# A change to a kernel

A Trainium2 kernel in raw Bass. Each change is traced through the code before it is run; then its result is given, and at the end why.

## The inputs

From the reference program:

~~~python
kernel_name = 'mk_decoder_preln_d2_seqx_r4_8e0d24'
~~~

The reference program's inputs, by name, type and shape:

~~~text
x: float32 [16, 256, 256]
ctx_1024: float32 [16, 256, 256]
L0_attn_ln1_w: float32 [256]
L0_attn_mu_r: float32 [256]
L0_attn_mu_k: float32 [256]
L0_attn_mu_v: float32 [256]
L0_attn_mu_w: float32 [256]
L0_attn_mu_g: float32 [256]
L0_attn_Wr: float32 [256, 256]
L0_attn_Wk: float32 [256, 256]
L0_attn_Wv: float32 [256, 256]
L0_attn_Wg: float32 [256, 256]
L0_attn_Wo: float32 [256, 256]
L0_attn_w0: float32 [256]
L0_attn_wA: float32 [256, 64]
L0_attn_wB: float32 [64, 256]
L0_attn_u: float32 [16, 16]
L0_attn_gn_w: float32 [16, 16]
L0_attn_gn_b: float32 [16, 16]
L0_attn_ln2_w: float32 [256]
L0_attn_ffn_w1: float32 [256, 1024]
L0_attn_ffn_w2: float32 [1024, 256]
L0_xattn_ln_gamma: float32 [256]
L0_xattn_ln_beta: float32 [256]
L0_xattn_w_q: float32 [256, 1024]
L0_xattn_w_kv: float32 [256, 2048]
L0_xattn_w_out: float32 [1024, 256]
L0_xattn_b_out: float32 [256]
L0_xattn_gate: float32 [1]
L0_ffn_clip_x: float32 [1]
L0_ffn_clip_down: float32 [1]
L0_ffn_w_gate: float32 [704, 256]
L0_ffn_w_up: float32 [704, 256]
L0_ffn_w_down: float32 [256, 704]
L1_attn_A_log: float32 [16]
L1_attn_B: float32 [16, 256]
L1_attn_C: float32 [256, 16]
L1_attn_D: float32 [256]
L1_attn_W_delta: float32 [256, 256]
L1_attn_b_delta: float32 [256]
L1_xattn_W: float32 [256, 256]
L1_xattn_b: float32 [256]
L1_ffn_weight_q: int8 [256, 256]
L1_ffn_weight_scale: float32 [256]
L1_ffn_bias: float32 [256]
~~~

## The kernel

This version passes the check below. Parts that the changes do not touch are left out, as marked.

~~~python
from contextlib import ExitStack
import concourse.bass as bass
from concourse import mybir
F32 = mybir.dt.float32
BF16 = mybir.dt.bfloat16
ALU = mybir.AluOpType
ACT = mybir.ActivationFunctionType
AX = mybir.AxisListType.X
P = 128
ROUND = 12582912.0
EPS_LN = 1e-5
EPS_RMS = 1e-6
EPS_GN = 1e-5
def later(b, n=1):
    return not isinstance(b, int) or b >= n
# ... lines 16 to 18 left out
    def __init__(self, sem, per=1):
        self.sem, self.per = sem, per
    def at(self, b, n=None):
        return self.sem, b * self.per + (self.per if n is None else n)
# ... lines 23 to 28 left out
    def tile(self, use):
        return self.banks[self.place[use][0]]
    def full_sem(self, use):
        return self.full[self.place[use][0]]
    def free_sem(self, use):
        return self.free[self.place[use][0]]
    def filled(self, use, b):
        k, i = self.place[use]
        return self.full[k], b * self.count[k] + i + 1
    def emptied(self, use, b):
        k, i = self.place[use]
        return self.free[k], b * self.count[k] + i + 1
# ... lines 41 to 47 left out
        self.eng, self.sem, self.total, self.base, self.n = eng, sem, 0, 0, 0
# ... lines 49 to 52 left out
    def loop(self, i, first, last):
        self.start()
        self.base = i * self.taken + (self.total - first * self.taken)
        self.rounds = last - first + 1
# ... lines 57 to 66 left out
    def link(self, ins):
        self.mark(ins)
        self.wait()
# ... lines 70 to 80 left out
    def ring(self, name, n, uses):
        return Ring([self.bank(f"{name}{k}") for k in range(n)],
                    [self.sem(f"{name}{k}_full") for k in range(n)],
                    [self.sem(f"{name}{k}_free") for k in range(n)], uses)
def one(t, b):
    return t[b:b + 1] if isinstance(b, int) else t[bass.ds(b, 1)]
def rows_of(t, b):
    return one(t, b).rearrange("o (k p) d -> p (o k) d", p=P)
# ... lines 89 to 93 left out
def pass_a(nc, w, x_d, ctx_d, x2_d, y2_d, v_d, amax_col):
    B, T, D = x_d.shape
# ... lines 96 to 101 left out
    XH = INNER // DH
    C = D // P
    TT = T // P
    HP = P // DK
    FC = FF // P
    IC = INNER // P
    HG = 4
    with ExitStack() as ctx:
        m = Core(nc, ctx, "a")
        sb, sem, flag = m.sb, m.sem, m.flag
# ... lines 112 to 120 left out
        cols = sb("cols", [P, 11, C])
# ... lines 122 to 157 left out
        cx, cxT = sb("cx", [P, TT, D]), sb("cxT", [P, C, T])
        xqT, xkT = sb("xqT", [P, IC, T]), sb("xkT", [P, IC, T])
        xv = sb("xv", [P, TT, INNER])
        ex = [sb(f"ex{k}", [P, TT, T]) for k in range(2)]
        exT = [sb(f"exT{k}", [P, TT, T]) for k in range(2)]
        nmax, esum, erec = (sb(n, [P, XH, TT]) for n in ("nmax", "esum", "erec"))
        xoT = xqT
        x2, y2 = sb("x2", [P, TT, D]), sb("y2", [P, TT, D])
# ... lines 166 to 168 left out
        O = m.ring("O", 1, ["o", "oR"])
# ... lines 170 to 172 left out
        S = m.ring("S", 2, [f"s{n}" for n in range(XH)])
# ... lines 174 to 182 left out
        x_in, xq_in, cx_in = flag("x_in", 16), flag("xq_in", 16), flag("cx_in", 16)
        v_out = flag("v_out", 16)
        vb_in = [flag(f"vb_in{f}", 16) for f in range(C)]
        out_done = flag("out_done", 32)
# ... lines 187 to 281 left out
            def power(flag_in, flag_out, b, n, dst, src):
                pool.wait_ge(*flag_in.at(b, n))
                pool.tensor_tensor(dst, src, mhalf[:, 0:TT], ALU.pow).then_inc(flag_out.sem, 1)
# ... lines 285 to 349 left out
            def evacuate(ring, use, b, dst, scale=1.0):
                act.wait_ge(*ring.filled(use, b))
                act.activation(dst, ring.tile(use)[:], ACT.Copy, scale=scale).then_inc(ring.free_sem(use), 1)
# ... lines 353 to 474 left out
        def _(dve):
            steps = Chain(dve, dve_step)
            link = steps.link
            def stats(src, st_, mv_):
                for t in range(TT):
                    ins = dve.bn_stats(st_[:, t, :], src[:, t, :])
                steps.mark(ins)
                steps.wait()
                dve.memset(wait_pad[:], 0.0)
                for t in range(TT):
                    ins = dve.bn_aggr(mv_[:, t, :], st_[:, t, :])
                link(ins)
            def normalise(dst, src, mv_, rs):
                for t in range(TT):
                    ins = dve.tensor_scalar(dst[:, t, :], src[:, t, :], mv_[:, t, 0:1], rs[:, t:t + 1],
                                            ALU.subtract, ALU.mult)
                return ins
# ... lines 492 to 572 left out
            def ffn(a):
                dve.wait_ge(*A.filled("z", a))
                ins = dve.tensor_tensor(z[:], z[:], A.tile("z")[:].rearrange("p (t d) -> p t d", t=TT), ALU.add)
                ins.then_inc(A.free_sem("z"), 1)
# ... lines 577 to 580 left out
                dve.tensor_scalar(qvar[:], qvar[:], EPS_RMS, None, ALU.add).then_inc(var_q.sem, 1)
# ... lines 582 to 585 left out
            def cross_norm(a):
# ... lines 587 to 589 left out
                ins.then_inc(A.free_sem("y"), 1)
# ... lines 591 to 595 left out
                normalise(hz, xq, qmv, qrstd).then_inc(xn_done.sem, 1)
            def head_max(a, n):
                dve.wait_ge(*S.filled(f"s{n}", a))
                dve.tensor_reduce(nmax[:, n, :], S.tile(f"s{n}")[:].rearrange("p (t k) -> p t k", t=TT), AX, ALU.max,
                                  negate=True).then_inc(nmax_done.sem, 1)
# ... lines 601 to 603 left out
            def head_scale(a, n):
                steps.wait()
# ... lines 606 to 609 left out
            def last_norm(a):
                dve.wait_ge(*A.filled("x2", a))
                dve.wait_ge(*xz_done.at(a))
                if later(a):
                    dve.wait_ge(*out_done.at(a - 1))
                ins = dve.tensor_tensor(x2[:], A.tile("x2")[:].rearrange("p (t d) -> p t d", t=TT), z[:], ALU.add)
                ins.then_inc(A.free_sem("x2"), 1)
                dve.wait_ge(*A.emptied("x2", a))
                stats(x2, qst, qmv)
                dve.tensor_scalar(qvar[:], qmv[:, :, 1], EPS_LN, None, ALU.add).then_inc(var_q.sem, 1)
# ... lines 620 to 709 left out
        def _(pe):
            def claim(ring, use, b):
                if not ring.first(use, b):
                    pe.wait_ge(*ring.clear(use, b))
            def turn(ring, use, b, src):
                claim(ring, use, b)
                for f in range(C):
                    for t in range(TT):
                        ins = pe.transpose(ring.tile(use)[:, f * T + t * P:f * T + (t + 1) * P],
                                           src[:, t, f * P:(f + 1) * P], ident[:])
                ins.then_inc(ring.full_sem(use), 1)
            def to_cols(ring, use, b, weight, act_cols, halves=C, first=0):
                claim(ring, use, b)
                for k in range(halves):
                    for kc in range(C):
                        ins = pe.matmul(ring.tile(use)[:, k * T:(k + 1) * T],
                                        lhsT=weight[:, kc, (first + k) * P:(first + k + 1) * P],
                                        rhs=act_cols[:, kc, :], start=kc == 0, stop=kc == C - 1)
                ins.then_inc(ring.full_sem(use), 1)
            def to_rows(ring, use, b, act_cols, weight, chunks):
                claim(ring, use, b)
                for t in range(TT):
                    for kc in range(chunks):
                        ins = pe.matmul(ring.tile(use)[:, t * D:(t + 1) * D], lhsT=act_cols[:, kc, t * P:(t + 1) * P],
                                        rhs=weight[:, kc, :], start=kc == 0, stop=kc == chunks - 1)
                ins.then_inc(ring.full_sem(use), 1)
# ... lines 736 to 769 left out
            def outputs(b, f):
# ... lines 771 to 774 left out
                dst = O.tile("o")[:, f * T:(f + 1) * T]
# ... lines 776 to 786 left out
            def turn_context(a):
                pe.wait_ge(*cx_in.at(a))
                turn(A, "cxT", a, cx)
            def context_keys(a, n):
                if n == 0:
                    pe.wait_ge(*A.emptied("cxT", a))
# ... lines 793 to 840 left out
            def weigh(a, n):
# ... lines 842 to 852 left out
                if r == HG - 1:
                    ins.then_inc(V.full_sem(f"pv{q}"), 1)
            def out_cross(a):
                claim(A, "x2", a)
                for t in range(TT):
                    for kc in range(IC):
                        if t == 0 and kc == IC - 2:
                            pe.wait_ge(*V.emptied(f"pv{XH // HG - 1}", a))
                        ins = pe.matmul(A.tile("x2")[:, t * D:(t + 1) * D], lhsT=xoT[:, kc, t * P:(t + 1) * P],
                                        rhs=wout[:, kc, :], start=kc == 0, stop=kc == IC - 1)
                ins.then_inc(A.full_sem("x2"), 1)
# ... lines 864 to 917 left out
def pass_bc(nc, w, ctx_d, x2_d, y2_d, y2_max, out_d):
    B, T, D = ctx_d.shape
    IM = w["L0_ffn_w_gate"].shape[0]
    NS = w["L1_attn_A_log"].shape[0]
    C = D // P
    TT = T // P
    IC = -(-IM // P)
    IL = IM - (IC - 1) * P
    PAIRS = B // 2
    TP = 2 * T
    rows_in = [P] * (IC - 1) + [IL]
    with ExitStack() as ctx:
# ... lines 930 to 934 left out
        wdT = sb("wdT", [P, IC, D], BF16)
        gs, us, ds = sb("gs", [P, IC]), sb("us", [P, IC]), sb("ds", [P, C])
        wdeltaT, wxT = sb("wdeltaT", [P, C, D]), sb("wxT", [P, C, D])
        bT, cT = sb("bT", [P, C, NS]), sb("cT", [NS, D])
        wqT = sb("wqT", [P, C, D], BF16)
        a_mean, one_mean = sb("a_mean", [P, NS]), sb("one_mean", [P, NS])
        cols = sb("cols", [P, 2 * C])
        dvec, wscale, bias, dsrow = (sb(n, [P, D]) for n in ("dvec", "wscale", "bias", "dsrow"))
        ident, identb = sb("ident", [P, P]), sb("identb", [P, P], BF16)
        mhalf = sb("mhalf", [P, TT])
        clip, sig, scale, inv = (sb(n, [P, 2]) for n in ("clip", "sig", "scale", "inv"))
        gmax = sb("gmax", [P, 2])
        with ExitStack() as ctx2:
            m2 = Core(nc, ctx2, "w")
# ... lines 949 to 961 left out
            loaded, cleared, made = m2.sem("loaded"), m2.sem("cleared"), m2.sem("made")
            zeroed = m2.sem("zeroed")
            quantised, bf_ident, scales_done = m2.sem("quantised"), m2.sem("bf_ident"), m2.sem("scales_done")
            max_done, exp_done, clip_exp = m2.sem("max_done"), m2.sem("exp_done"), m2.sem("clip_exp")
            diag_done = m2.sem("diag_done")
            step = m2.sem("step")
            W = m2.ring("W", 4, [f"g{i}" for i in range(IC)] + [f"u{i}" for i in range(IC)]
# ... lines 969 to 989 left out
            def _(pool):
                make_identity(pool, ident, zeroed, made)
                pool.memset(mhalf[:], -0.5).then_inc(made, 1)
                pool.memset(one_mean[:], 1.0 / D).then_inc(made, 1)
                pool.memset(ones[:], 1.0).then_inc(made, 1)
                pool.wait_ge(made, 4)
                pool.partition_all_reduce(gmax[:, 0:1], y2_max[:], P, bass.bass_isa.ReduceOp.max).then_inc(max_done, 1)
            @block.scalar
            def _(act):
                act.wait_ge(loaded, N_LOADED)
                act.activation(a_mean[:], alog[:], ACT.Exp).then_inc(exp_done, 1)
                act.activation(sig[:], clip[:], ACT.Exp, scale=-1.0).then_inc(clip_exp, 1)
                def evacuate(use, dst, src):
                    act.wait_ge(*W.filled(use, 0))
                    act.activation(dst, src, ACT.Copy).then_inc(W.free_sem(use), 1)
# ... lines 1005 to 1008 left out
                for i, n in enumerate(rows_in):
                    evacuate(f"d{i}", wdT[0:n, i, :], W.tile(f"d{i}")[:].bitcast(BF16)[0:n, 0:D])
                evacuate("wq", wqT[:].rearrange("p c n -> p (c n)"), W.tile("wq")[:].bitcast(BF16)[:, 0:C * D])
                evacuate("delta", wdeltaT[:].rearrange("p c n -> p (c n)"), W.tile("delta")[:])
                evacuate("wx", wxT[:].rearrange("p c n -> p (c n)"), W.tile("wx")[:])
                evacuate("b", bT[:].rearrange("p c n -> p (c n)"), W.tile("b")[:, 0:C * NS])
                evacuate("c", cT[:], W.tile("c")[0:NS, 0:D])
                evacuate("vec", cols[:], W.tile("vec")[:, 0:2 * C])
                evacuate("dsrow", dsrow[:], W.tile("dsrow")[:, 0:D])
            @block.vector
            def _(dve):
                steps = Chain(dve, step)
# ... lines 1021 to 1026 left out
                dve.tensor_copy(identb[:], ident[:]).then_inc(bf_ident, 1)
# ... lines 1028 to 1031 left out
                for r, q, s, i in ((wg_r, wg_q, gs, ginv), (wu_r, wu_q, us, uinv), (wd_r, wd_q, ds, dinv)):
# ... lines 1033 to 1040 left out
                    dve.tensor_scalar(q[:], r[:], -ROUND, None, ALU.add).then_inc(quantised, 1)
# ... lines 1042 to 1050 left out
                dve.wait_ge(max_done, 1)
# ... lines 1052 to 1056 left out
            def _(pe):
                def claim(use):
                    if not W.first(use, 0):
                        pe.wait_ge(*W.clear(use, 0))
# ... lines 1061 to 1100 left out
                    ins = pe.matmul(W.tile("dsrow")[:, f * P:(f + 1) * P], lhsT=ones[:], rhs=dsdiag[:, f, :],
                                    start=True, stop=True)
                ins.then_inc(W.full_sem("dsrow"), 1)
        with ExitStack() as ctx2:
            m2 = Core(nc, ctx2, "b")
            y = m2.sb("y", [P, 2 * TT, D])
            yq = m2.sb("yq", [P, 2 * TT, D], BF16)
            yqT = m2.sb("yqT", [P, C, TP], BF16)
            silu = [m2.sb(f"silu{k}", [P, TP]) for k in range(2)]
            pmax, wait_pad = m2.sb("pmax", [P, 1]), m2.sb("wait_pad", [P, 1])
# ... lines 1111 to 1113 left out
            y_in, yf_done, yq_done = m2.flag("y_in", 16), m2.flag("yf_done"), m2.flag("yq_done")
            step, max_ready, max_done = m2.sem("step"), m2.sem("max_ready"), m2.sem("max_done")
            block = ctx2.enter_context(nc.Block())
            @block.sync
            def _(sp):
                def load(g):
                    if later(g):
                        sp.wait_ge(*yq_done.at(g - 1))
# ... lines 1122 to 1127 left out
            def _(act):
                def pair(g):
                    if later(g):
                        act.wait_ge(*U.filled(f"u{IC - 1}", g - 1))
                    act.wait_ge(*Tq.filled("yq", g))
                    act.activation(yqT[:].rearrange("p c t -> p (c t)"), Tq.tile("yq")[:].bitcast(BF16), ACT.Copy
                                   ).then_inc(Tq.free_sem("yq"), 1)
                    for i, n in enumerate(rows_in):
# ... lines 1136 to 1140 left out
                        act.activation(silu[i % 2][0:n, :], G.tile(f"g{i}")[0:n, :], ACT.Silu, scale=gs[0:n, i:i + 1]
                                       ).then_inc(G.free_sem(f"g{i}"), 1)
# ... lines 1143 to 1146 left out
            def _(dve):
                steps = Chain(dve, step)
                link = steps.link
                def quantise(g):
                    dve.wait_ge(*y_in.at(g))
                    link(dve.tensor_scalar(y[:], y[:], inv[:, 0:1], ROUND, ALU.mult, ALU.add))
                    link(dve.tensor_scalar(y[:], y[:], ROUND + 127.0, ROUND - 128.0, ALU.min, ALU.max))
                    if later(g):
                        dve.wait_ge(*Tq.filled("yq", g - 1))
                    dve.tensor_scalar(yq[:], y[:], -ROUND, None, ALU.add).then_inc(yq_done.sem, 1)
                def at(g, n):
                    return slice(g * n, (g + 1) * n) if isinstance(g, int) else bass.ds(g * n, n)
                def hidden(g):
                    for i, n in enumerate(rows_in):
                        dve.wait_ge(*U.filled(f"u{i}", g))
                        dve.wait_ge(*G.emptied(f"g{i}", g))
                        dve.scalar_tensor_tensor(hid[0:n, i, at(g, TP)], U.tile(f"u{i}")[0:n, :], us[0:n, i:i + 1],
                                                 silu[i % 2][0:n, :], ALU.mult, ALU.mult
                                                 ).then_inc(U.free_sem(f"u{i}"), 1)
                def largest(g):
# ... lines 1167 to 1169 left out
                    link(dve.tensor_reduce(pmax[:], hid[:, :, at(g, TP)], mybir.AxisListType.XY, ALU.max,
                                           apply_absolute_value=True))
# ... lines 1172 to 1183 left out
                dve.wait_ge(max_done, 1)
                link(dve.tensor_tensor(scale[:, 1:2], sig[:, 1:2], gmax[:, 1:2], ALU.mult))
                link(dve.reciprocal(inv[:, 1:2], scale[:, 1:2]))
                link(dve.tensor_scalar(dsrow[:], dsrow[:], scale[:, 1:2], None, ALU.mult))
            @block.gpsimd
            def _(pool):
                pool.wait_ge(max_ready, 1)
                pool.partition_all_reduce(gmax[:, 1:2], hid_max[:], P, bass.bass_isa.ReduceOp.max).then_inc(max_done, 1)
            @block.tensor
            def _(pe):
                def claim(ring, use, b):
                    if not ring.first(use, b):
                        pe.wait_ge(*ring.clear(use, b))
                def pair(g):
                    pe.wait_ge(*yq_done.at(g))
                    claim(Tq, "yq", g)
                    t = Tq.tile("yq")[:].bitcast(BF16)
                    for f in range(C):
                        for k in range(2 * TT):
                            ins = pe.transpose(t[:, f * TP + k * P:f * TP + (k + 1) * P], yq[:, k, f * P:(f + 1) * P],
                                               identb[:])
                    ins.then_inc(Tq.full_sem("yq"), 1)
                    pe.wait_ge(*Tq.emptied("yq", g))
                    for i, n in enumerate(rows_in):
                        for ring, use, wt in ((G, f"g{i}", wgT), (U, f"u{i}", wuT)):
                            claim(ring, use, g)
                            for kc in range(C):
                                ins = pe.matmul(ring.tile(use)[0:n, :], lhsT=wt[:, kc, i * P:i * P + n],
                                                rhs=yqT[:, kc, :], start=kc == 0, stop=kc == C - 1)
                            ins.then_inc(ring.full_sem(use), 1)
                pair(0)
                with pe.Fori(1, PAIRS) as g:
                    pair(g)
        with ExitStack() as ctx2:
            m2 = Core(nc, ctx2, "d")
            sb2, flag = m2.sb, m2.flag
            x2, x3, x4, x5 = (sb2(n, [P, TT, D]) for n in ("x2", "x3", "x4", "x5"))
            hr, hq = sb2("hr", [P, IC, T]), sb2("hq", [P, IC, T], BF16)
            y1, y2, y3, res, dy = (sb2(n, [P, TT, D]) for n in ("y1", "y2", "y3", "res", "dy"))
            y1T, y2T, qT, pT = (sb2(n, [P, C, T]) for n in ("y1T", "y2T", "qT", "pT"))
            za, zr = sb2("za", [P, C, T]), sb2("zr", [P, C, T])
            dA, dlt, dbx, hs = (sb2(n, [NS, T]) for n in ("dA", "dlt", "dbx", "hs"))
            cx, cxT = sb2("cx", [P, TT, D]), sb2("cxT", [P, C, T])
            ex = sb2("ex", [P, TT, T])
            nmax, esum, erec = (sb2(n, [P, TT]) for n in ("nmax", "esum", "erec"))
            yq, yqT = sb2("yq", [P, TT, D], BF16), sb2("yqT", [P, C, T], BF16)
            ymax, yscale, yinv = (sb2(n, [P, TT]) for n in ("ymax", "yscale", "yinv"))
            o6, rb = sb2("o6", [P, TT, D]), sb2("rb", [P, TT, D])
            st = [sb2(f"st{k}", [P, TT, 6]) for k in range(3)]
            mv = [sb2(f"mv{k}", [P, TT, 2]) for k in range(3)]
# ... lines 1234 to 1240 stand in the diff
            var_done = [flag(f"var_done{k}") for k in range(3)]
            rstd_done = [flag(f"rstd_done{k}") for k in range(3)]
            hr_done, hq_done, x3_done, y1_done = flag("hr_done"), flag("hq_done"), flag("x3_done"), flag("y1_done")
            zl_done, sp_done = flag("zl_done"), flag("sp_done")
            dA_done, hs_done, dy_done, r_done = flag("dA_done"), flag("hs_done"), flag("dy_done"), flag("r_done")
            n2_done, max_done, ex_done = flag("n2_done"), flag("max_done"), flag("ex_done")
            yq_done, rb_done, o6_done = flag("yq_done"), flag("rb_done"), flag("o6_done")
# ... lines 1248 to 1280 stand in the diff
            def _(pool):
# ... lines 1282 to 1308 stand in the diff
                steps = Chain(act, astep)
                def evacuate(ring, use, b, dst, cast=False):
# ... lines 1311 to 1363 stand in the diff
                steps = Chain(dve, step)
                link = steps.link
                def stats(k, src):
                    for t in range(TT):
                        ins = dve.bn_stats(st[k][:, t, :], src[:, t, :])
                    link(ins)
                    dve.memset(wait_pad[:], 0.0)
                    for t in range(TT):
                        ins = dve.bn_aggr(mv[k][:, t, :], st[k][:, t, :])
                    link(ins)
                    dve.tensor_scalar(var[k][:], mv[k][:, :, 1], EPS_LN, None, ALU.add).then_inc(var_done[k].sem, 1)
                def normalise(k, b, dst, src):
                    dve.wait_ge(*rstd_done[k].at(b))
                    for t in range(TT):
                        ins = dve.tensor_scalar(dst[:, t, :], src[:, t, :], mv[k][:, t, 0:1], rstd[k][:, t:t + 1],
                                                ALU.subtract, ALU.mult)
# ... lines 1380 to 1404 stand in the diff
                    dve.tensor_tensor(dbx[:], R1.tile("bx")[0:NS, 0:T], dlt[:], ALU.mult
                                      ).then_inc(R1.free_sem("bx"), 1)
                    dve.wait_ge(*R1.emptied("bx", b))
# ... lines 1408 to 1475 stand in the diff
                def claim(ring, use, b):
                    if not ring.first(use, b):
                        pe.wait_ge(*ring.clear(use, b))
                def turn(ring, use, b, src, idn=ident, cast=False):
                    claim(ring, use, b)
                    t_ = ring.tile(use)[:].bitcast(BF16) if cast else ring.tile(use)[:]
                    for f in range(C):
                        for t in range(TT):
                            ins = pe.transpose(t_[:, f * T + t * P:f * T + (t + 1) * P],
                                               src[:, t, f * P:(f + 1) * P], idn[:])
                    ins.then_inc(ring.full_sem(use), 1)
                def to_cols(ring, use, b, weight, act_cols):
                    claim(ring, use, b)
                    for k in range(C):
                        for kc in range(C):
                            ins = pe.matmul(ring.tile(use)[:, k * T:(k + 1) * T],
                                            lhsT=weight[:, kc, k * P:(k + 1) * P],
                                            rhs=act_cols[:, kc, :], start=kc == 0, stop=kc == C - 1)
                    ins.then_inc(ring.full_sem(use), 1)
                def to_rows(ring, use, b, act_cols, weight, ks):
                    claim(ring, use, b)
                    for t in range(TT):
                        for kc, n in enumerate(ks):
                            ins = pe.matmul(ring.tile(use)[:, t * D:(t + 1) * D],
                                            lhsT=act_cols[0:n, kc, t * P:(t + 1) * P], rhs=weight[0:n, kc, :],
                                            start=kc == 0, stop=kc == len(ks) - 1)
                    ins.then_inc(ring.full_sem(use), 1)
                def small(ring, use, b, parts):
                    claim(ring, use, b)
                    for k, (lhs, cols_) in enumerate(parts):
                        for kc in range(C):
# ... lines 1507 to 1554 stand in the diff
    B, T, D = x_d.shape
    x2_d = nc.dram_tensor("x2_scratch", (B, T, D), F32).ap()
    y2_d = nc.dram_tensor("y2_scratch", (B, T, D), F32).ap()
    v_d = nc.dram_tensor("v_scratch", (B, D, T), F32).ap()
    with nc.sbuf_tensor("y2_max", [P, 1], F32) as y2_max:
        pass_a(nc, w, x_d, ctx_d, x2_d, y2_d, v_d, y2_max)
        pass_bc(nc, w, ctx_d, x2_d, y2_d, y2_max, out)
def kernel(**inputs):
    import numpy as np
    import concourse.bacc as bacc
    from concourse import mybir as _mybir
    from concourse.bass_utils import run_bass_kernel_spmd
    nc = bacc.Bacc("TRN2", target_bir_lowering=False, num_devices=1)
    arrays, aps = {}, {}
    for name, value in inputs.items():
        a = np.ascontiguousarray(value)
        if a.dtype == np.int8:
# ... lines 1572 to 1578 left out
~~~

## The check

Each version is built for the chip and then run in the instruction-level simulator with its race detector on. The run must end, and the outputs must be finite and agree with the reference within bounds. A version can fail by a data race, a semaphore race, a deadlock, NaN or inf, wrong values, a read of memory that it has not written, or a refusal by the build. The simulator fills memory that was never written with NaN and refuses most reads of bytes that still belong to an earlier tile.

## Change 1, to the kernel above

~~~diff
--- before.py
+++ after.py
@@ -1234,7 +1234,8 @@
             var = [sb2(f"var{k}", [P, TT]) for k in range(3)]
             rstd = [sb2(f"rstd{k}", [P, TT]) for k in range(3)]
             wait_pad = sb2("wait_pad", [P, 1])
-            R1 = m2.ring("R1", 3, ["down", "y1T", "z", "bx", "dd", "yo"])
+            R0 = m2.ring("R0", 1, ["down", "y1T"])
+            R1 = m2.ring("R1", 2, ["z", "bx", "dd", "yo"])
             R2 = m2.ring("R2", 3, ["cxT", "y2T", "q", "s", "pT", "pv"])
             R3 = m2.ring("R3", 2, ["yqT", "out"])
             x2_in, cx_in, out_done = flag("x2_in", 16), flag("cx_in", 16), flag("out_done", 16)
@@ -1248,33 +1249,35 @@
             step, astep = m2.sem("step"), m2.sem("astep")
             block = ctx2.enter_context(nc.Block())
             def rounds(eng, body, steps=None):
-                body(0, None, None)
-                body(1, 0, None)
+                body(0, None, None, None)
+                body(1, 0, None, None)
+                body(2, 1, 0, None)
                 if steps:
                     steps.start()
-                body(2, 1, 0)
-                with eng.Fori(3, B) as b:
+                body(3, 2, 1, 0)
+                with eng.Fori(4, B) as a:
                     if steps:
-                        steps.loop(b, 3, B - 1)
-                    body(b, b - 1, b - 2)
+                        steps.loop(a, 4, B - 1)
+                    body(a, a - 1, a - 2, a - 3)
                     if steps:
                         steps.end_loop()
-                body(None, B - 1, B - 2)
-                body(None, None, B - 1)
+                body(None, B - 1, B - 2, B - 3)
+                body(None, None, B - 1, B - 2)
+                body(None, None, None, B - 1)
             @block.sync
             def _(sp):
-                def body(b1, b2, b3):
-                    if b1 is not None:
-                        if later(b1):
-                            sp.wait_ge(*x3_done.at(b1 - 1))
-                        sp.dma_start(x2[:], rows_of(x2_d, b1)).then_inc(x2_in.sem, 16)
-                    if b2 is not None:
-                        if later(b2):
-                            sp.wait_ge(*R2.filled("pv", b2 - 1))
-                        sp.dma_start(cx[:], rows_of(ctx_d, b2)).then_inc(cx_in.sem, 16)
-                    if b3 is not None:
-                        sp.wait_ge(*o6_done.at(b3))
-                        sp.dma_start(rows_of(out_d, b3), o6[:]).then_inc(out_done.sem, 16)
+                def body(a, b, c, d):
+                    if a is not None:
+                        if later(a):
+                            sp.wait_ge(*x3_done.at(a - 1))
+                        sp.dma_start(x2[:], rows_of(x2_d, a)).then_inc(x2_in.sem, 16)
+                    if c is not None:
+                        if later(c):
+                            sp.wait_ge(*R2.filled("pv", c - 1))
+                        sp.dma_start(cx[:], rows_of(ctx_d, c)).then_inc(cx_in.sem, 16)
+                    if d is not None:
+                        sp.wait_ge(*o6_done.at(d))
+                        sp.dma_start(rows_of(out_d, d), o6[:]).then_inc(out_done.sem, 16)
                 rounds(sp, body)
                 sp.wait_ge(*out_done.at(B - 1))
             @block.gpsimd
@@ -1282,27 +1285,31 @@
                 def power(k, b):
                     pool.wait_ge(*var_done[k].at(b))
                     pool.tensor_tensor(rstd[k][:], var[k][:], mhalf[:], ALU.pow).then_inc(rstd_done[k].sem, 1)
-                def body(b1, b2, b3):
-                    if b3 is not None:
-                        power(2, b3)
-                        if later(b3):
-                            pool.wait_ge(*o6_done.at(b3 - 1))
+                def body(a, b, c, d):
+                    if b is not None:
+                        pool.wait_ge(*y1_done.at(b))
+                        pool.tensor_tensor(dy[:], y1[:], dvec[:].unsqueeze(1).to_broadcast([P, TT, D]), ALU.mult
+                                           ).then_inc(dy_done.sem, 1)
+                        pool.wait_ge(*dy_done.at(b))
+                        if later(b):
+                            pool.wait_ge(*R1.emptied("yo", b - 1))
+                        pool.tensor_tensor(res[:], x3[:], dy[:], ALU.add).then_inc(r_done.sem, 1)
+                    if d is not None:
+                        pool.wait_ge(*R2.emptied("pv", d))
+                        if later(d):
+                            pool.wait_ge(*o6_done.at(d - 1))
                         pool.tensor_tensor(rb[:], x5[:], bias[:].unsqueeze(1).to_broadcast([P, TT, D]), ALU.add
                                            ).then_inc(rb_done.sem, 1)
-                    if b2 is not None:
-                        power(1, b2)
-                    if b1 is not None:
-                        power(0, b1)
-                        pool.wait_ge(*y1_done.at(b1))
-                        pool.tensor_tensor(dy[:], y1[:], dvec[:].unsqueeze(1).to_broadcast([P, TT, D]), ALU.mult
-                                           ).then_inc(dy_done.sem, 1)
-                        pool.wait_ge(*dy_done.at(b1))
-                        if later(b1):
-                            pool.wait_ge(*R1.emptied("yo", b1 - 1))
-                        pool.tensor_tensor(res[:], x3[:], dy[:], ALU.add).then_inc(r_done.sem, 1)
-                        pool.wait_ge(*zl_done.at(b1))
-                        pool.wait_ge(*R1.emptied("z", b1))
+                    if b is not None:
+                        pool.wait_ge(*zl_done.at(b))
+                        pool.wait_ge(*R1.emptied("z", b))
                         pool.tensor_tensor(za[:], za[:], zr[:], ALU.add).then_inc(sp_done.sem, 1)
+                    if a is not None:
+                        power(0, a)
+                    if b is not None:
+                        power(1, b)
+                    if c is not None:
+                        power(2, c)
                 rounds(pool, body)
             @block.scalar
             def _(act):
@@ -1311,53 +1318,52 @@
                     act.wait_ge(*ring.filled(use, b))
                     src = ring.tile(use)[:].bitcast(BF16)[:, 0:C * T] if cast else ring.tile(use)[:]
                     act.activation(dst[:].rearrange("p c t -> p (c t)"), src, ACT.Copy).then_inc(ring.free_sem(use), 1)
-                def soft_plus(b):
-                    act.wait_ge(*R1.filled("z", b))
-                    if later(b):
-                        act.wait_ge(*R1.filled("dd", b - 1))
+                def z_parts(b, dst, func):
                     for f in range(C):
-                        act.activation(za[:, f, :], R1.tile("z")[:, f * T:(f + 1) * T], ACT.Abs,
-                                       bias=cols[:, f:f + 1])
-                    for f in range(C):
-                        ins = act.activation(zr[:, f, :], R1.tile("z")[:, f * T:(f + 1) * T], ACT.Relu,
+                        ins = act.activation(dst[:, f, :], R1.tile("z")[:, f * T:(f + 1) * T], func,
                                              bias=cols[:, f:f + 1])
-                    ins.then_inc(R1.free_sem("z"), 1)
-                    act.wait_ge(*R1.emptied("z", b))
-                    steps.link(act.activation(za[:], za[:], ACT.Exp, scale=-1.0))
-                    act.activation(za[:], za[:], ACT.Ln, bias=1.0).then_inc(zl_done.sem, 1)
+                    return ins
                 def decay(b):
                     act.wait_ge(*R1.filled("dd", b))
                     if later(b):
                         act.wait_ge(*hs_done.at(b - 1))
                     act.activation(dA[:], R1.tile("dd")[0:NS, 0:T], ACT.Exp)
                     act.activation(dlt[:], R1.tile("dd")[0:NS, T:2 * T], ACT.Copy).then_inc(R1.free_sem("dd"), 1)
-                def body(b1, b2, b3):
-                    if b2 is not None:
-                        evacuate(R2, "cxT", b2, cxT)
-                    if b3 is not None:
-                        evacuate(R3, "yqT", b3, yqT, cast=True)
-                    if b2 is not None:
-                        evacuate(R2, "y2T", b2, y2T)
-                        act.wait_ge(*R2.filled("q", b2))
+                def body(a, b, c, d):
+                    if c is not None:
+                        evacuate(R2, "cxT", c, cxT)
+                    if b is not None:
+                        act.wait_ge(*R1.filled("z", b))
+                        if later(b):
+                            act.wait_ge(*R1.filled("dd", b - 1))
+                        z_parts(b, za, ACT.Abs)
+                    if c is not None:
+                        evacuate(R2, "y2T", c, y2T)
+                    if b is not None:
+                        z_parts(b, zr, ACT.Relu).then_inc(R1.free_sem("z"), 1)
+                        act.wait_ge(*R1.emptied("z", b))
+                        steps.link(act.activation(za[:], za[:], ACT.Exp, scale=-1.0))
+                        act.activation(za[:], za[:], ACT.Ln, bias=1.0).then_inc(zl_done.sem, 1)
+                    if c is not None:
+                        act.wait_ge(*R2.filled("q", c))
                         for f in range(C):
                             ins = act.activation(qT[:, f, :], R2.tile("q")[:, f * T:(f + 1) * T], ACT.Identity,
                                                  bias=cols[:, C + f:C + f + 1])
                         ins.then_inc(R2.free_sem("q"), 1)
-                    if b1 is not None:
-                        evacuate(R1, "y1T", b1, y1T)
-                    if b2 is not None:
-                        act.wait_ge(*max_done.at(b2))
+                    if d is not None:
+                        evacuate(R3, "yqT", d, yqT, cast=True)
+                    if c is not None:
+                        act.wait_ge(*max_done.at(c))
                         for t in range(TT):
                             ins = act.activation(ex[:, t, :], R2.tile("s")[:, t * T:(t + 1) * T], ACT.Exp,
                                                  bias=nmax[:, t:t + 1], accum_out=esum[:, t:t + 1])
                         ins.then_inc(R2.free_sem("s"), 1)
-                    if b1 is not None:
-                        act.wait_ge(*R1.filled("z", b1))
-                        soft_plus(b1)
-                    if b2 is not None:
-                        evacuate(R2, "pT", b2, pT)
-                    if b1 is not None:
-                        decay(b1)
+                    if b is not None:
+                        decay(b)
+                    if c is not None:
+                        evacuate(R2, "pT", c, pT)
+                    if a is not None:
+                        evacuate(R0, "y1T", a, y1T)
                 rounds(act, body, steps)
             @block.vector
             def _(dve):
@@ -1380,25 +1386,38 @@
                     return ins
                 def rows(tile):
                     return tile[:].rearrange("p (t d) -> p t d", t=TT)
-                def quantise_hidden(b):
+                def round_hidden(b):
                     src = hid[:, :, b * T:(b + 1) * T] if isinstance(b, int) else hid[:, :, bass.ds(b * T, T)]
                     dve.tensor_scalar(hr[:], src, inv[:, 1:2], ROUND, ALU.mult, ALU.add).then_inc(hr_done.sem, 1)
                     dve.wait_ge(*hr_done.at(b))
                     link(dve.tensor_scalar(hr[:], hr[:], ROUND + 127.0, ROUND - 128.0, ALU.min, ALU.max))
+                def quantise_hidden(b):
                     if later(b):
-                        dve.wait_ge(*R1.filled("down", b - 1))
+                        dve.wait_ge(*R0.filled("down", b - 1))
                     dve.tensor_scalar(hq[:], hr[:], -ROUND, None, ALU.add).then_inc(hq_done.sem, 1)
                 def down(b):
-                    dve.wait_ge(*R1.filled("down", b))
+                    dve.wait_ge(*R0.filled("down", b))
                     if later(b):
                         dve.wait_ge(*r_done.at(b - 1))
-                    dve.tensor_tensor(x3[:], rows(R1.tile("down")), dsrow[:].unsqueeze(1).to_broadcast([P, TT, D]),
-                                      ALU.mult).then_inc(R1.free_sem("down"), 1)
-                    dve.wait_ge(*R1.emptied("down", b))
+                    dve.tensor_tensor(x3[:], rows(R0.tile("down")), dsrow[:].unsqueeze(1).to_broadcast([P, TT, D]),
+                                      ALU.mult).then_inc(R0.free_sem("down"), 1)
+                    dve.wait_ge(*R0.emptied("down", b))
                     dve.wait_ge(*x2_in.at(b))
                     dve.tensor_tensor(x3[:], x3[:], x2[:], ALU.add).then_inc(x3_done.sem, 1)
                     dve.wait_ge(*x3_done.at(b))
                     stats(0, x3)
+                def quantise(d):
+                    link(normalise(2, d, y3, x5))
+                    link(dve.tensor_reduce(ymax[:], y3[:], AX, ALU.max, apply_absolute_value=True))
+                    link(dve.tensor_scalar(yscale[:], ymax[:], 1e-6, 1.0 / 127.0, ALU.max, ALU.mult))
+                    link(dve.reciprocal(yinv[:], yscale[:]))
+                    for t in range(TT):
+                        ins = dve.tensor_scalar(y3[:, t, :], y3[:, t, :], yinv[:, t:t + 1], ROUND, ALU.mult, ALU.add)
+                    link(ins)
+                    link(dve.tensor_scalar(y3[:], y3[:], ROUND + 127.0, ROUND - 128.0, ALU.min, ALU.max))
+                    if later(d):
+                        dve.wait_ge(*R3.filled("yqT", d - 1))
+                    dve.tensor_scalar(yq[:], y3[:], -ROUND, None, ALU.add).then_inc(yq_done.sem, 1)
                 def scan(b):
                     dve.wait_ge(*R1.filled("bx", b))
                     dve.wait_ge(*R1.emptied("dd", b))
@@ -1408,68 +1427,61 @@
                     if later(b):
                         dve.wait_ge(*R1.filled("yo", b - 1))
                     dve.tensor_tensor_scan(hs[:], dA[:], dbx[:], 0.0, ALU.mult, ALU.add).then_inc(hs_done.sem, 1)
-                def body(b1, b2, b3):
-                    if b1 is not None:
-                        quantise_hidden(b1)
-                    if b3 is not None:
-                        stats(2, x5)
-                    if b2 is not None:
-                        stats(1, x4)
-                    if b3 is not None:
-                        link(normalise(2, b3, y3, x5))
-                        link(dve.tensor_reduce(ymax[:], y3[:], AX, ALU.max, apply_absolute_value=True))
-                        link(dve.tensor_scalar(yscale[:], ymax[:], 1e-6, 1.0 / 127.0, ALU.max, ALU.mult))
-                        link(dve.reciprocal(yinv[:], yscale[:]))
-                        for t in range(TT):
-                            ins = dve.tensor_scalar(y3[:, t, :], y3[:, t, :], yinv[:, t:t + 1], ROUND, ALU.mult,
-                                                    ALU.add)
-                        link(ins)
-                        link(dve.tensor_scalar(y3[:], y3[:], ROUND + 127.0, ROUND - 128.0, ALU.min, ALU.max))
-                        if later(b3):
-                            dve.wait_ge(*R3.filled("yqT", b3 - 1))
-                        dve.tensor_scalar(yq[:], y3[:], -ROUND, None, ALU.add).then_inc(yq_done.sem, 1)
-                    if b2 is not None:
-                        if later(b2):
-                            dve.wait_ge(*R2.filled("y2T", b2 - 1))
-                        normalise(1, b2, y2, x4).then_inc(n2_done.sem, 1)
-                    if b1 is not None:
-                        down(b1)
-                    if b3 is not None:
-                        dve.wait_ge(*R3.filled("out", b3))
-                        if later(b3):
-                            dve.wait_ge(*out_done.at(b3 - 1))
+                def body(a, b, c, d):
+                    if c is not None:
+                        if later(c):
+                            dve.wait_ge(*R2.filled("y2T", c - 1))
+                        normalise(1, c, y2, x4).then_inc(n2_done.sem, 1)
+                    if d is not None:
+                        quantise(d)
+                    if a is not None:
+                        round_hidden(a)
+                    if c is not None:
+                        dve.wait_ge(*R2.filled("s", c))
+                        dve.tensor_reduce(nmax[:], rows(R2.tile("s")), AX, ALU.max, negate=True
+                                          ).then_inc(max_done.sem, 1)
+                    if a is not None:
+                        quantise_hidden(a)
+                    if b is not None:
+                        scan(b)
+                    if d is not None:
+                        dve.wait_ge(*R3.filled("out", d))
+                        if later(d):
+                            dve.wait_ge(*out_done.at(d - 1))
                         for t in range(TT):
                             ins = dve.scalar_tensor_tensor(o6[:, t, :], R3.tile("out")[:, t * D:(t + 1) * D],
                                                            yscale[:, t:t + 1], wscale[:], ALU.mult, ALU.mult)
                         ins.then_inc(R3.free_sem("out"), 1)
-                        dve.wait_ge(*R3.emptied("out", b3))
-                        dve.wait_ge(*rb_done.at(b3))
+                        dve.wait_ge(*R3.emptied("out", d))
+                        dve.wait_ge(*rb_done.at(d))
                         dve.tensor_tensor(o6[:], o6[:], rb[:], ALU.add).then_inc(o6_done.sem, 1)
-                    if b2 is not None:
-                        dve.wait_ge(*R2.filled("s", b2))
-                        dve.tensor_reduce(nmax[:], rows(R2.tile("s")), AX, ALU.max, negate=True
-                                          ).then_inc(max_done.sem, 1)
-                    if b1 is not None:
-                        if later(b1):
-                            dve.wait_ge(*R1.filled("y1T", b1 - 1))
-                            dve.wait_ge(*dy_done.at(b1 - 1))
-                        normalise(0, b1, y1, x3).then_inc(y1_done.sem, 1)
-                    if b2 is not None:
-                        dve.wait_ge(*R2.emptied("s", b2))
+                    if a is not None:
+                        down(a)
+                    if c is not None:
+                        dve.wait_ge(*R2.emptied("s", c))
                         link(dve.reciprocal(erec[:], esum[:]))
-                        dve.wait_ge(*R2.filled("pv", b2))
+                        dve.wait_ge(*R2.filled("pv", c))
                         for t in range(TT):
                             ins = dve.scalar_tensor_tensor(x5[:, t, :], R2.tile("pv")[:, t * D:(t + 1) * D],
                                                            erec[:, t:t + 1], x4[:, t, :], ALU.mult, ALU.add)
                         ins.then_inc(R2.free_sem("pv"), 1)
-                        dve.wait_ge(*R2.emptied("pv", b2))
-                    if b1 is not None:
-                        scan(b1)
-                        dve.wait_ge(*R1.filled("yo", b1))
-                        dve.wait_ge(*r_done.at(b1))
+                    if b is not None:
+                        if later(b):
+                            dve.wait_ge(*R2.emptied("pv", b - 1))
+                        dve.wait_ge(*R1.filled("yo", b))
+                        dve.wait_ge(*r_done.at(b))
                         dve.tensor_tensor(x4[:], rows(R1.tile("yo")), res[:], ALU.add
                                           ).then_inc(R1.free_sem("yo"), 1)
-                        dve.wait_ge(*R1.emptied("yo", b1))
+                        dve.wait_ge(*R1.emptied("yo", b))
+                        stats(1, x4)
+                    if a is not None:
+                        if later(a):
+                            dve.wait_ge(*R0.filled("y1T", a - 1))
+                            dve.wait_ge(*dy_done.at(a - 1))
+                        normalise(0, a, y1, x3).then_inc(y1_done.sem, 1)
+                    if c is not None:
+                        dve.wait_ge(*R2.emptied("pv", c))
+                        stats(2, x5)
                 rounds(dve, body, steps)
             @block.tensor
             def _(pe):
@@ -1507,48 +1519,52 @@
                             ins = pe.matmul(ring.tile(use)[0:NS, k * T:(k + 1) * T], lhsT=lhs(kc),
                                             rhs=cols_[:, kc, :], start=kc == 0, stop=kc == C - 1)
                     ins.then_inc(ring.full_sem(use), 1)
-                def body(b1, b2, b3):
-                    if b2 is not None:
-                        pe.wait_ge(*cx_in.at(b2))
-                        turn(R2, "cxT", b2, cx)
-                    if b1 is not None:
-                        pe.wait_ge(*hq_done.at(b1))
-                        to_rows(R1, "down", b1, hq, wdT, rows_in)
-                    if b3 is not None:
-                        pe.wait_ge(*yq_done.at(b3))
-                        turn(R3, "yqT", b3, yq, identb, cast=True)
-                    if b2 is not None:
-                        pe.wait_ge(*n2_done.at(b2))
-                        turn(R2, "y2T", b2, y2)
-                    if b3 is not None:
-                        pe.wait_ge(*R3.emptied("yqT", b3))
-                        to_rows(R3, "out", b3, yqT, wqT, [P] * C)
-                    if b2 is not None:
-                        pe.wait_ge(*R2.emptied("y2T", b2))
-                        to_cols(R2, "q", b2, wxT, y2T)
-                        pe.wait_ge(*R2.emptied("q", b2))
-                        pe.wait_ge(*R2.emptied("cxT", b2))
-                        to_rows(R2, "s", b2, qT, cxT, [P] * C)
-                    if b1 is not None:
-                        pe.wait_ge(*y1_done.at(b1))
-                        turn(R1, "y1T", b1, y1)
-                        pe.wait_ge(*R1.emptied("y1T", b1))
-                        to_cols(R1, "z", b1, wdeltaT, y1T)
-                        small(R1, "bx", b1, [(lambda kc: bT[:, kc, :], y1T)])
-                    if b2 is not None:
-                        pe.wait_ge(*R2.emptied("s", b2))
-                        turn(R2, "pT", b2, ex)
-                        pe.wait_ge(*R2.emptied("pT", b2))
-                        to_rows(R2, "pv", b2, pT, cx, [P] * TT)
-                    if b1 is not None:
-                        pe.wait_ge(*sp_done.at(b1))
-                        small(R1, "dd", b1, [(lambda kc: a_mean[:], za), (lambda kc: one_mean[:], za)])
-                        pe.wait_ge(*hs_done.at(b1))
-                        claim(R1, "yo", b1)
+                def body(a, b, c, d):
+                    if c is not None:
+                        pe.wait_ge(*cx_in.at(c))
+                        turn(R2, "cxT", c, cx)
+                    if b is not None:
+                        pe.wait_ge(*R0.emptied("y1T", b))
+                        to_cols(R1, "z", b, wdeltaT, y1T)
+                    if c is not None:
+                        pe.wait_ge(*n2_done.at(c))
+                        turn(R2, "y2T", c, y2)
+                    if b is not None:
+                        small(R1, "bx", b, [(lambda kc: bT[:, kc, :], y1T)])
+                    if c is not None:
+                        pe.wait_ge(*R2.emptied("y2T", c))
+                        to_cols(R2, "q", c, wxT, y2T)
+                        pe.wait_ge(*R2.emptied("q", c))
+                        pe.wait_ge(*R2.emptied("cxT", c))
+                        to_rows(R2, "s", c, qT, cxT, [P] * C)
+                    if d is not None:
+                        pe.wait_ge(*yq_done.at(d))
+                        turn(R3, "yqT", d, yq, identb, cast=True)
+                    if b is not None:
+                        pe.wait_ge(*sp_done.at(b))
+                        small(R1, "dd", b, [(lambda kc: a_mean[:], za), (lambda kc: one_mean[:], za)])
+                    if c is not None:
+                        pe.wait_ge(*R2.emptied("s", c))
+                        turn(R2, "pT", c, ex)
+                    if d is not None:
+                        pe.wait_ge(*R3.emptied("yqT", d))
+                        to_rows(R3, "out", d, yqT, wqT, [P] * C)
+                    if a is not None:
+                        pe.wait_ge(*hq_done.at(a))
+                        to_rows(R0, "down", a, hq, wdT, rows_in)
+                    if c is not None:
+                        pe.wait_ge(*R2.emptied("pT", c))
+                        to_rows(R2, "pv", c, pT, cx, [P] * TT)
+                    if b is not None:
+                        pe.wait_ge(*hs_done.at(b))
+                        claim(R1, "yo", b)
                         for t in range(TT):
                             ins = pe.matmul(R1.tile("yo")[:, t * D:(t + 1) * D], lhsT=hs[:, t * P:(t + 1) * P],
                                             rhs=cT[:], start=True, stop=True)
                         ins.then_inc(R1.full_sem("yo"), 1)
+                    if a is not None:
+                        pe.wait_ge(*y1_done.at(a))
+                        turn(R0, "y1T", a, y1)
                 rounds(pe, body)
 def build(nc, w, out):
     x_d, ctx_d = w["x"], w["ctx_1024"]
~~~

### Trace

1. The diff, hunk by hunk.
   - Rings: the three-bank R1 with six uses becomes R0 (one bank: down, y1T) plus R1 (two banks: z, bx, dd, yo). R2 (3) and R3 (2) stay.
   - `rounds`: four stages a, b, c, d one batch apart; loop `Fori(4, B)`; `steps.start()` before `body(3, 2, 1, 0)`.
   - sync: x2 load on a, cx load on c, o6 store on d.
   - gpsimd: dy, res, rb, za, then powers 0, 1, 2; new wait `R2.emptied("pv", d)`.
   - scalar: za/zr split round the y2T evacuation; y1T last, from R0.
   - vector: `round_hidden` split from `quantise_hidden`; `quantise(d)`; stats moved to the end of the producing round.
   - tensor: new interleaving; y1T is filled last.

2. Space. Banks were 3+3+2 = 8 and are 1+2+3+2 = 8. Each ring bank brings two semaphores, so that count is unchanged too. No SBUF tile is added.

3. R0 counts. Both uses sit on the one bank, so down(a) fills to 2a+1 and y1T(a) to 2a+2. PE runs `to_rows(R0, "down", a...)` and later `turn(R0, "y1T", a, y1)`, each with a claim. At a=0: down full 1, DVE frees to 1, y1T full 2, ACT frees to 2. At a=1 the down claim needs 2. The free semaphore has two incrementing engines, but each fill waits for the preceding release, so increments cannot swap. The claim in `turn` closes it.

4. R1 placement. The ring constructor's lines are left out. With the in-turn placement that the printed `filled` arithmetic suits, z and dd share bank 0, bx and yo bank 1. PE order is z, bx, dd, yo, matching the use order. dd waits for z's release (ACT Relu), yo for bx's (`dbx`), next z for dd's (`dlt`), next bx for yo's (x4). None of those releases depends on the waiting fill.

5. Chain counts. Does the measured round have the loop's number of links? Round 3 has a=3, b=2, c=1, d=0, all present. The `later` branches hold only waits, no links: `if later(d): dve.wait_ge(*R3.filled("yqT", d - 1))`. So DVE and ACT take equal steps in round 3 and in each loop trip. Rounds 0 to 2 enter only through `total`, and `first` is 4 in `steps.loop(a, 4, B - 1)`. Consistent with a start before body 3.

6. Trips and B. Round 0 is (0,-,-,-), round 1 (1,0,-,-), round 2 (2,1,0,-), round 3 (3,2,1,0); the loop starts at a=4 with d=1. The tail is (-,B-1,B-2,B-3), (-,-,B-1,B-2), (-,-,-,B-1): each batch passes each stage once. Batches 0 to 3 on a are peeled, and B is 16 (`B, T, D = ctx_d.shape`, with ctx_1024 [16, 256, 256]), so the peeled rounds and the loop fit.

7. Deadlock in a middle round, say a=5, b=4, c=3, d=2. DVE starts with `normalise(1, 3)`, whose rstd came from `power(1, b)` a round earlier, then `quantise(2)` from last round's power 2. PE passes cxT(3), z(4) (y1T(4) released last round), y2T(3), bx(4), q(3), s(3). ACT goes cxT, za, y2T, zr, Exp, Ln, q: every fill it awaits comes in that same PE order. Pool's za sum follows Ln, so PE's dd(4) is reached after yqT(2).

8. Same round, second half. ACT evacuates yqT(2), then ex(3) waits for the max, which DVE issues after `quantise(2)` and `round_hidden(5)`; it needs only s(3). decay(4) needs dd(4), already in front of pT(3) on PE. DVE `quantise_hidden(5)` needs down(4), last round. scan(4) needs dd released by decay, which follows ex and thus an earlier DVE instruction. DVE out(2) needs PE out(2), behind pT(3), which needs ex. down(5) on PE needs hq(5), ahead of out on DVE. pv(3) needs pT evacuated; yo(4) needs hs(4), ahead of out. No back edge.

9. Does Pool close a cycle? y1(5) needs power 0, behind the za sum on Pool and var0 from `down(5)`; `down(5)` needs `r_done(4)`, issued earlier on Pool. rb(2) needs `R2.emptied("pv", 2)` from last round and o6(1). power(1, 4) follows power 0 while DVE produces var1 before y1(5): no wait in the other direction. power(2, 3) needs stats 2, after y1(5), which of the three powers needs only power 0, and dy(4), issued earlier on Pool. Acyclic.

10. sync. Within a round it waits for o6(d) last; the next cx load follows. That load needs pv(c-1), already filled; PE awaits it only in the next round, whose earlier DVE work o6(d) does not depend on. x2(a) waits x3_done(a-1). One DMA is in flight per flag: o6(d) itself waits `out_done.at(d - 1)`, so no increments of two transfers mix.

11. x4 is overwritten by batch b while c is live. Readers of x4(c): `normalise(1, c)` at the round's head and the x5 sum. DVE issues x5(c) before x4(b), and `dve.wait_ge(*R2.emptied("pv", b - 1))` with b-1 = c waits for the last x5 instruction. For b=0 no reader exists. Safe.

12. x5. Writer is batch c; readers of the older x5(d) are `normalise(2, d)`, linked, and Pool's rb(d). DVE passes `rb_done.at(d)` in the out part, before the x5 write. Pool's read has its own producer wait, `R2.emptied("pv", d)`, incremented by the last x5 piece. `stats(2, x5)` is behind `R2.emptied("pv", c)`.

13. x3, y1, res, dy. x3(a) waits `r_done.at(a - 1)`, after Pool read x3(b). y1(a) waits y1T(a-1) filled and dy_done(a-1). Pool reads y1 and x3 after `y1_done.at(b)`. res(b) waits yo(b-1) emptied, the x4 sum that read res. SBUF y1T is rewritten by ACT only after PE's transposes y1T(a), behind z(b) and bx(b) in PE order; the Trainium skill's TensorE page says matmuls complete in program order.

14. za and zr. ACT's Abs waits dd(b-1) filled, which follows sp_done(b-1) and the matmuls that read za; zr's Pool reader is thereby done as well. Exp reads za after `R1.emptied("z", b)`, on the last Relu, later than Abs in ACT's strict FIFO queue (ScalarE queues are strict FIFO, per the skill's PSUM page). z stays in its bank through both reads, since the release is on Relu.

15. Attention tiles. cxT(c+1) claims the bank of s(c), released by ex. nmax(c) is rewritten after s(c) filled, hence after ex(c-1). ex(c) is rewritten after max(c), hence after s(c), behind pT(c-1) on PE. esum(c) follows max_done(c), after DVE's linked reciprocal(c-1). cx reloads after pv. s is read by DVE then by ACT after max_done, so no bank is read by two engines at once.

16. Statistics. var1(b), mv1 and rstd1 are rewritten after `normalise(1, c)`, which waited rstd_done1(c), so Pool's read of var1(c) is over. var2(c) likewise follows `normalise(2, d)`; var0(a) follows `normalise(0, a-1)`. hr is linked in `round_hidden` before `quantise_hidden` reads it; hq waits the previous down. dA and dlt wait hs_done(b-1), hs waits yo(b-1), y2 waits y2T(c-1), yq waits yqT(d-1). yscale(d) is rewritten after out(d-1) was waited for through `R3.emptied`.

17. Tail and legality. In (-,-,B-1,B-2) x4 has no writer and x5(B-1) is summed after rb_done(B-2). No new operand kind appears: Pool touches only SBUF, with waits alone on PSUM semaphores, and each matmul keeps its shape.

18. Weighing. No fault is found. The riskiest new access is the x4(b) write while batch c still needs x4, closed by `R2.emptied("pv", b - 1)`; next is rb's read of x5, closed by `R2.emptied("pv", d)` and `rb_done`. Left open are the unseen ring and chain helpers. The forecast is a pass.

Verdict before the run: it passes the check (chance of passing: 88 in 100).

### Result

The version passed the check.

## Why change 1 passed

A near version failed with a data race:

~~~text
RaceCondition: Single-core race (core 0)
WRITE(d_x4) without proper synchronization with prior op READ(d_x4) which is DVE instruction #2878, but this WRITE is only synchronized with DVE instructions through #2877.
Prior Instruction I-5375 : DVE TensorScalarPtr wait:S[d_R22_full]>=2 out=[dt.float32@d_x5_set:[[512, 128], [1, 256]]] in=[dt.float32@d_R22_set:[[512, 128], [1, 256]], dt.float32@d_erec_set:[[2, 128], [1, 1]], dt.float32@d_x4_set:[[512, 128], [1, 256]]] op0=AluOpType.mult reverse0=False op1=AluOpType.add reverse1=False apply_transpose=False is_tensor_scalar_addr=False is_scalar_tensor_tensor=True is_tensor_tensor_scan=False negate_second_output=False 
[cut]
~~~

From that version to this one:

~~~diff
--- before.py
+++ after.py
@@ -1467,4 +1467,6 @@
                         ins.then_inc(R2.free_sem("pv"), 1)
                     if b is not None:
+                        if later(b):
+                            dve.wait_ge(*R2.emptied("pv", b - 1))
                         dve.wait_ge(*R1.filled("yo", b))
                         dve.wait_ge(*r_done.at(b))
~~~

In `body(a, b, c, d)` on DVE, the x5 sum of batch c reads x4, and the next block writes x4 for batch b, which is c+1. The old body waited `dve.wait_ge(*R2.emptied("pv", b2))` right after the x5 sum. The change moves that wait down to just before `stats(2, x5)`, after the x4 write, so the write needs a wait of its own.

`dve.wait_ge(*R2.emptied("pv", b - 1))` is that wait. The increment on `R2.free_sem("pv")` sits on the last x5 instruction.

The near version differs only by the two lines that hold this wait. Its message names a WRITE of `d_x4` against a READ in a scalar-tensor-tensor writing `d_x5_set` from `d_R22_set`, `d_erec_set` and `d_x4_set`: the x5 sum. That read waited for `d_R22_full` at 2. With the uses placed in turn, which the left-out ring lines do not show, q and pv share that bank, so 2 is pv of batch 0. The write, whose instruction is cut off, is likely x4 of batch 1 in `body(2, 1, 0, None)`.

The deciding rule comes from the message: the checker wants the DVE write synchronised with DVE's own earlier read, and program order alone did not satisfy it. The other reuses keep explicit waits, such as `rb_done.at(d)` before x5 is overwritten.

On a chip. No chip run of this version is shown, and a pass in the simulator leaves that open.

The trace in hindsight. The forecast was right. Step 11 decided it: it named the x4 overwrite and the `R2.emptied("pv", b - 1)` wait that the near version lacks.

Step 10 is false in "already filled". The next cx load waits for the pv fill that PE issues after out(d) and down(a), while of these three o6(d) needs only out(d), so pv may still be pending. No cycle follows, since that fill needs nothing from the later load.

Steps 11 and 12 leave a reader out of their lists: `stats(1, x4)` and `stats(2, x5)` also read x4 and x5, in the round that writes them. Those reads are linked in `stats`, so the conclusions stand.

Step 4 guessed the R1 placement from left-out ring lines; steps 3 and 5 also lean on unprinted helpers. The pass settles that no deadlock or race arises from them in the simulator, and that B suits the peeled rounds.

To carry over. When a software pipeline is reordered so that a batch's reader and the next batch's writer of one buffer become neighbours on DVE, check that a wait on the reader's completion stands before the writer, and has not moved below it with other code.
